# Gated cross-attention followed by a top-two mixture-of-experts feed-forward layer

A Trainium2 kernel in raw Bass, and a series of changes to it. Each change is traced through the code, then its result is given.

The first part loops over pairs of batches: SP loads rows, Vector normalizes, PE transposes and multiplies, Scalar evaluates exponentials, and the updated rows and normalized rows go to DRAM. A routing stage then builds a table of row numbers and weights per expert, with `HI` = 9 tiles per expert, the last one 51 rows long. The second part loops over 8 experts: Pool gathers rows through three buffers, PE transposes them and runs both layers in 48 steps, Scalar applies Gelu and copies the upper part of the turned rows, and Vector makes the other upper and lower parts and weighs the results. Pool adds each result tile into `out` by indirect DMA. Engines are ordered against each other by explicit semaphores, and inside the loops the thresholds are counted from the loop index.

## The inputs

The reference program's inputs, by name, type and shape:

~~~text
x: float32 [8, 512, 512]
ctx_1024: float32 [8, 512, 512]
g_xattn: float32 [1]
g_ffn: float32 [1]
L0_xattn_w_igate: float32 [4, 1536]
L0_xattn_b_igate: float32 [4]
L0_xattn_w_fgate: float32 [4, 1536]
L0_xattn_b_fgate: float32 [4]
L0_xattn_ln_weight: float32 [512]
L0_ffn_Wg: float32 [8, 512]
L0_ffn_W1: float32 [8, 512, 2048]
L0_ffn_b1: float32 [8, 2048]
L0_ffn_W2: float32 [8, 2048, 512]
L0_ffn_b2: float32 [8, 512]
~~~

## The kernel

This version passes the check below. Parts that the changes do not touch are left out, as marked.

~~~python
from contextlib import ExitStack
import concourse.bass as bass
from concourse import mybir
F32 = mybir.dt.float32
F32R = mybir.dt.float32r
I32 = mybir.dt.int32
U32 = mybir.dt.uint32
ALU = mybir.AluOpType
ACT = mybir.ActivationFunctionType
AX = mybir.AxisListType
P = 128
B, S, D = 8, 512, 512
NH = 4
DH = D // NH
ST = S // P
KT = D // P
E = 8
HID = 2048
HT = HID // P
TOK = B * S
TT = TOK // P
TOPK = 2
CAP = int(round(TOPK * TOK * 1.05 / E))
HI = -(-CAP // P)
TAIL = CAP - (HI - 1) * P
PAD = P
NQ = TOPK * TT
LN_EPS = 1e-5
NORM_EPS = 1e-6
SCORE_SCALE = float(DH) ** -0.5
VW = DH + 2
GR = 36
DROPPED = 1000.0
LOWEST = -3.0e38
class Chain:
    def __init__(self, engine, signal, turn=0, per_turn=0):
        self.engine, self.sem, self.turn, self.per_turn, self.n = engine, signal, turn, per_turn, 0
    def __call__(self, ins):
        self.n += 1
        ins.then_inc(self.sem, 1)
        self.engine.wait_ge(self.sem, self.turn * self.per_turn + self.n)
    def closed(self):
        assert self.n == self.per_turn, (self.sem, self.n)
def build(nc, x, ctx_in, g_xattn, g_ffn, w_ig, b_ig, w_fg, b_fg, ln_w, w_router, w1, b1, w2, b2, out):
    x_rows = x.rearrange("b (t p) d -> b p t d", p=P)
    ctx_rows = ctx_in.rearrange("b (t p) (h c) -> b t p h c", p=P, h=NH)
    xn_dram = nc.dram_tensor("xn_rows", (TOK + PAD, D), F32, kind="Internal").ap()
    negmax_dram = nc.dram_tensor("negmax_rows", (B, NH * S), F32, kind="Internal").ap()
    out_rows = out[0:TOK, :].rearrange("(b t p) d -> b p t d", b=B, p=P)
    xn_rows = xn_dram[0:TOK, :].rearrange("(b t p) d -> b p t d", b=B, p=P)
    stack = ExitStack()
    with stack:
        def sb(name, shape, dt=F32, where=stack):
            return where.enter_context(nc.sbuf_tensor(name, shape, dt))
        def sem(name):
            return stack.enter_context(nc.semaphore(name))
        PS = stack.enter_context(nc.psum_tensor("PS", [P, 8, 512], F32))
        ident = sb("ident", [P, P])
        b1_all = sb("b1_all", [P, E * HT])
        slot_row = sb("slot_row", [P, E * HI], I32)
        slot_weight = sb("slot_weight", [P, E * HI])
        a_mem = ExitStack()
        ones = sb("ones", [P, S], F32, a_mem)
        zeros = sb("zeros", [P, D], F32, a_mem)
        logits = sb("logits", [P, TT, E], F32, a_mem)
        gate_bias = sb("gate_bias", [GR, 1], F32, a_mem)
        tanh_x = sb("tanh_x", [P, 1], F32, a_mem)
        wrouter = sb("wrouter", [P, KT, E], F32, a_mem)
# ... lines 69 to 83 left out
        g_cum = sb("g_cum", [NH, S], F32, a_mem)
        g_max = sb("g_max", [NH, S], F32, a_mem)
        g_rows = sb("g_rows", [GR, S], F32, a_mem)
        g_neg = sb("g_neg", [NH, S], F32, a_mem)
        cols = [sb(f"cols{p}", [P, ST, GR], F32, a_mem) for p in range(2)]
        expneg = [sb(f"expneg{p}", [P, ST, NH], F32, a_mem) for p in range(2)]
        st6 = sb("st6", [P, ST * NH, 6], F32, a_mem)
        sm = sb("sm", [P, 10, ST * NH], F32, a_mem)
        wload = sb("wload", [GR, 3 * D], F32, a_mem)
        rload = sb("rload", [E, D], F32, a_mem)
        bload = sb("bload", [E * HT, P], F32, a_mem)
        iota_e = sb("iota_e", [P, NQ, E], F32, a_mem)
        iota_p = sb("iota_p", [P, P], F32, a_mem)
        token = sb("token", [P, NQ], F32, a_mem)
        upper = sb("upper", [P, P], F32, a_mem)
        prob = sb("prob", [P, TT, E], F32, a_mem)
        work = sb("work", [P, NQ, E], F32, a_mem)
        chosen = sb("chosen", [P, NQ, E], F32, a_mem)
        base = sb("base", [P, NQ, E], F32, a_mem)
        rb = sb("rb", [P, 8, NQ], F32, a_mem)
        rb_i = sb("rb_i", [P, 3, NQ], I32, a_mem)
        one_lo = sb("one_lo", [P, 4, P], F32, a_mem)
        hi_vals = sb("hi_vals", [P, 4, 2, E * HI], F32, a_mem)
        pad_row = sb("pad_row", [P, 1], F32, a_mem)
        row_f = sb("row_f", [P, E * HI], F32, a_mem)
        a_mem.close()
        w_hi = sb("w_hi", [P, HT, 2 * D], F32R)
        w_lo = sb("w_lo", [P, HT, 2 * D], F32R)
        xa = [sb(f"xa{i}", [P, KT, 512], F32R) for i in range(2)]
        xb = [sb(f"xb{i}", [P, KT, 512], F32R) for i in range(2)]
        xt = [sb(f"xt{i}", [P, KT, TAIL + 1], F32R) for i in range(2)]
        h_raw = sb("h_raw", [P, 2, 512])
        h_hi = sb("h_hi", [P, 2, 512], F32R)
        h_lo = sb("h_lo", [P, 2, 512], F32R)
        y_out = sb("y_out", [P, 3, D])
        b2_row = sb("b2_row", [P, D])
        b1_now = sb("b1_now", [P, HT])
        weight_now = sb("weight_now", [P, HI])
        rows_now = sb("rows_now", [P, HI], I32)
        rows_next = sb("rows_next", [P, 4], I32)
        raw = sb("raw", [P, 2, 2, 2 * D])
        gathered = sb("gathered", [P, 3, D])
        const_in = sem("const_in")
        pool_const = sem("pool_const")
        weights_turned = sem("weights_turned")
        consts_ready = sem("consts_ready")
        tanh_made = sem("tanh_made")
        v_setup = sem("v_setup")
        batch_in = [sem(f"batch_in{p}") for p in range(2)]
        ln_var_made = sem("ln_var_made")
        ln_seed_made = sem("ln_seed_made")
        q_made = sem("q_made")
        turn_made = sem("turn_made")
        turn_copied = sem("turn_copied")
        gates_made = sem("gates_made")
        gates_taken = sem("gates_taken")
        abs_made = sem("abs_made")
        softplus_made = sem("softplus_made")
        negrow_made = sem("negrow_made")
        negrow_out = sem("negrow_out")
        negmax_in = [sem(f"negmax_in{p}") for p in range(2)]
        gate_rows_made = sem("gate_rows_made")
        cols_made = sem("cols_made")
        cols_copied = sem("cols_copied")
        expneg_made = sem("expneg_made")
        decay_made = sem("decay_made")
        decay_masked = sem("decay_masked")
        scores_made = sem("scores_made")
        scored = sem("scored")
        head_summed = sem("head_summed")
        head_copied = sem("head_copied")
        x1_made = sem("x1_made")
        xn_made = sem("xn_made")
        x1_stored = sem("x1_stored")
        xn_stored = sem("xn_stored")
        logits_made = sem("logits_made")
        logits_copied = sem("logits_copied")
        v_chain = sem("v_chain")
        a_chain = sem("a_chain")
        b_chain = sem("b_chain")
        b_sub = sem("b_sub")
        b_exp = sem("b_exp")
        choice_made = sem("choice_made")
        ranks_made = sem("ranks_made")
        onehot_made = sem("onehot_made")
        onehot_used = sem("onehot_used")
# ... lines 170 to 173 left out
        w_ready = sem("w_ready")
        row_in = [sem(f"row_in{i}") for i in range(3)]
        rows_turned = sem("rows_turned")
        x_upper = sem("x_upper")
        x_ready = sem("x_ready")
        h_summed = sem("h_summed")
        h_made = sem("h_made")
        h_split = sem("h_split")
        y_step = sem("y_step")
        y_tile = sem("y_tile")
        y_taken = sem("y_taken")
        y_ready = sem("y_ready")
        y_added = sem("y_added")
        b2_in = sem("b2_in")
# ... lines 188 to 191 left out
        V, A, G, T = nc.vector, nc.scalar, nc.gpsimd, nc.tensor
        N_CONST = 11
        PAIRS = B // 2
        TURN, GATE, MISC, SCORE, HEAD = 0, 2, 3, 4, 6
# ... lines 196 to 198 left out
        YB, HB, XB = 0, 4, 6
        def small(k, n=ST):
            return sm[:, k, 0:n]
        FULL0, LAST, FULL1 = (0, 4, 512), (HI - 1, 1, TAIL), (4, 4, 512)
        CHUNKS = [FULL0, LAST, FULL1]
        STEPS = len(CHUNKS) * HT
        TURNS = [(LAST, 0)] + [(FULL1, t) for t in range(4)] + [(FULL0, t) for t in range(4)]
        xbuf = {FULL0: xa, LAST: xt, FULL1: xb}
        passed = sem("passed")
        def wait_apart(eng, signal, value):
            eng.wait_ge(signal, value)
            eng.sem_inc(passed, 1)
        block = stack.enter_context(nc.Block())
        @block.sync
        def _(sp):
            sp.wait_ge(pool_const, 1)
            sp.dma_start(wload[0:NH, :], w_fg).then_inc(const_in, 16)
            sp.dma_start(wload[32:32 + NH, :], w_ig).then_inc(const_in, 16)
            sp.dma_start(gate_bias[0:NH, :], b_fg.rearrange("(h o) -> h o", o=1)).then_inc(const_in, 16)
            sp.dma_start(gate_bias[32:32 + NH, :], b_ig.rearrange("(h o) -> h o", o=1)).then_inc(const_in, 16)
            sp.dma_start(rload[:, :], w_router).then_inc(const_in, 16)
            sp.dma_start(bload[:, :], b1.rearrange("e (j p) -> (e j) p", p=P)).then_inc(const_in, 16)
            sp.dma_start(tanh_x[:, :], g_xattn.partition_broadcast(P)).then_inc(const_in, 16)
            sp.dma_start(tanh_f[:, :], g_ffn.partition_broadcast(P)).then_inc(const_in, 16)
            sp.dma_start(gvec[:, :], ln_w.partition_broadcast(P)).then_inc(const_in, 16)
            sp.dma_start(xn_dram[TOK:TOK + PAD, :], zeros[:, :]).then_inc(const_in, 16)
            sp.dma_start(out[TOK:TOK + PAD, :], zeros[:, :]).then_inc(const_in, 16)
            with sp.Fori(0, PAIRS) as i:
                wait_apart(sp, x1_stored, i * 32)
                wait_apart(sp, head_summed, i * 8)
                for p in range(2):
                    sp.dma_start(xs[p][:, :, :], x_rows[i * 2 + p]).then_inc(batch_in[p], 16)
                    for t in range(ST):
                        sp.dma_start(vs[p][:, t, :, 0:DH], ctx_rows[i * 2 + p, t]).then_inc(batch_in[p], 16)
                for p in range(2):
                    wait_apart(sp, negrow_made, i * 2 + (p + 1))
                    sp.dma_start(negmax_dram[i * 2 + p].rearrange("(h s) -> h s", h=NH), g_neg[:, :]).then_inc(negrow_out, 16)
                    wait_apart(sp, negrow_out, i * 32 + 16 * (p + 1))
                    wait_apart(sp, decay_made, i * 8)
                    sp.dma_start(negmax[p][:, :, :].rearrange("q h s -> q (h s)"),
                                 negmax_dram[i * 2 + p].partition_broadcast(P)).then_inc(negmax_in[p], 16)
                for p in range(2):
                    wait_apart(sp, x1_made, i * 2 + (p + 1))
                    sp.dma_start(out_rows[i * 2 + p], xs[p][:, :, :]).then_inc(x1_stored, 16)
                    wait_apart(sp, xn_made, i * 2 + (p + 1))
                    sp.dma_start(xn_rows[i * 2 + p], xn[:, :, :]).then_inc(xn_stored, 16)
            def load_weights(e, g, wait):
                if wait is not None:
                    wait_apart(sp, raw_used, wait)
                for jj in range(2):
                    j = 2 * g + jj
                    sp.dma_start(raw[:, g % 2, jj, 0:D].rearrange("p (k c) -> p k c", k=KT),
                                 w1[e].rearrange("(k p) n -> p k n", p=P)[:, :, j * P:(j + 1) * P]).then_inc(raw_in[g % 2], 16)
                sp.dma_start(raw[:, g % 2, :, D:2 * D],
                             w2[e, 2 * g * P:(2 * g + 2) * P, :].rearrange("(j p) n -> p j n", p=P)).then_inc(raw_in[g % 2], 16)
            for g in range(HT // 2):
                load_weights(0, g, None if g < 2 else 2 * (g - 1))
            def load_b2(e):
                wait_apart(sp, y_taken, e * HI)
                sp.dma_start(b2_row[:, :], b2[e].partition_broadcast(P)).then_inc(b2_in, 16)
            with sp.Fori(0, E - 1) as e:
                load_b2(e)
                for g in range(HT // 2):
                    load_weights(e + 1, g, e * HT + (HT + 2 * (g - 1)))
            load_b2(E - 1)
            sp.wait_ge(y_added, 16 * HI * E)
# ... lines 265 to 268 left out
        def _(pool):
# ... lines 270 to 298 left out
            pool.wait_ge(const_in, 16 * N_CONST)
            def gather(rows, n, ring, free):
                if free is not None:
                    wait_apart(pool, rows_turned, free)
                G.indirect_dma_start(out=gathered[0:n, ring, :], out_offset=None, in_=xn_dram[:, :],
                                     in_offset=bass.IndirectOffsetOnAxis(ap=rows[0:n, :], axis=0)
                                     ).then_inc(row_in[ring], 16)
            def add_rows(e, tile, n, u):
                wait_apart(pool, y_ready, e * HI + (u + 1))
                wait_apart(pool, y_added, e * (16 * HI) + 16 * u)
                G.indirect_dma_start(out=out[:, :], out_offset=bass.IndirectOffsetOnAxis(ap=rows_now[0:n, tile:tile + 1], axis=0),
                                     in_=y_out[0:n, u % 3, :], in_offset=None, compute_op=ALU.add,
                                     bounds_check=TOK + PAD - 1, oob_is_err=True).then_inc(y_added, 16)
            for t in range(4):
                gather(slot_row[:, t:t + 1], P, t % 3, None if t < 3 else t - 2)
            def expert(e, last):
                wait_apart(pool, y_added, e * (16 * HI))
                G.tensor_copy(rows_now[:, :], slot_row[:, bass.ds(e * HI, HI)]).then_inc(rows_copied, 1)
                wait_apart(pool, rows_copied, e + 1)
                for m in range(5):
                    chunk, t = TURNS[m]
                    n = TAIL if chunk is LAST else P
                    gather(rows_now[:, chunk[0] + t:chunk[0] + t + 1], n, (4 + m) % 3, e * HI + (m + 2))
                for u in range(4):
                    add_rows(e, u, P, u)
                add_rows(e, HI - 1, TAIL, 4)
                if not last:
                    G.tensor_copy(rows_next[:, :], slot_row[:, bass.ds(e * HI + HI, 4)]).then_inc(next_copied, 1)
                    wait_apart(pool, next_copied, e + 1)
                    for m in range(5, 9):
                        gather(rows_next[:, m - 5:m - 4], P, (4 + m) % 3, e * HI + (m + 2))
                for u in range(4):
                    add_rows(e, 4 + u, P, 5 + u)
# ... lines 332 to 335 left out
        def _(pe):
            pe.wait_ge(const_in, 16 * N_CONST)
            pe.wait_ge(pool_const, 4)
            for k in range(3 * KT):
                T.transpose(PS[:, 0, k * GR:(k + 1) * GR], wload[:, k * P:(k + 1) * P], ident[0:GR, 0:GR])
            for k in range(KT):
                T.transpose(PS[:, 1, k * E:(k + 1) * E], rload[:, k * P:(k + 1) * P], ident[0:E, 0:E])
            T.transpose(PS[:, 2, 0:P], bload[:, :], ident[:, :]).then_inc(weights_turned, 1)
            pe.wait_ge(consts_ready, 1)
            with pe.Fori(0, PAIRS) as i:
                def turn(pos, wide):
                    pe.wait_ge(turn_copied, i * 24 + max(pos - 1, 0))
                    for k in range(KT):
                        ins = T.transpose(PS[:, TURN + pos % 2, k * P:(k + 1) * P], wide[k], ident[:, :])
                    ins.then_inc(turn_made, 1)
                for p in range(2):
                    for t in range(ST):
                        pe.wait_ge(q_made, i * 8 + (4 * p + t + 1))
                        turn(8 * p + t, [qn[:, t, k * P:(k + 1) * P] for k in range(KT)])
                    pe.wait_ge(batch_in[p], i * 80 + 80)
                    for t in range(ST):
                        turn(8 * p + 4 + t, [vs[p][:, t, k, 0:DH] for k in range(KT)])
                    pe.wait_ge(turn_copied, i * 24 + 8 * (p + 1))
                    pe.wait_ge(gates_taken, i * 2 + p)
                    for k in range(2 * KT):
                        src = qT[p][:, k, :] if k < KT else kT[p][:, k - KT, :]
                        ins = T.matmul(PS[0:GR, GATE, :], wgate[:, k, :], src, start=(k == 0), stop=(k == 2 * KT - 1))
                    ins.then_inc(gates_made, 1)
                for p in range(2):
                    wait_apart(pe, gate_rows_made, i * 2 + (p + 1))
                    wait_apart(pe, cols_copied, i * 2 + p)
                    for t in range(ST):
                        ins = T.transpose(cols_ps[:, t, :], g_rows[:, t * P:(t + 1) * P], ident[0:GR, 0:GR])
                    ins.then_inc(cols_made, 1)
                def scores(n):
                    p, h = n // NH, n % NH
                    for t in range(ST):
                        pe.wait_ge(scored, i * 32 + max(4 * n + t - 1, 0))
                        T.matmul(PS[:, SCORE + t % 2, 0:S - t * P], kT[p][:, h, t * P:(t + 1) * P],
                                 qT[p][:, h, t * P:S], start=True, stop=True).then_inc(scores_made, 1)
                def outputs(n):
                    p, h = n // NH, n % NH
                    pe.wait_ge(head_copied, i * 8 + n)
                    for s in range(ST):
                        pe.wait_ge(scored, i * 32 + (4 * n + s + 1))
                        for t in range(s + 1):
                            ins = T.matmul(head_ps[:, s, 0:DH + 1], decay[n % 2][:, t, s * P:(s + 1) * P],
                                           vs[p][:, t, h, 0:DH + 1], start=(t == 0), stop=(t == s))
                    ins.then_inc(head_summed, 1)
# ... lines 385 to 387 left out
                        scores(n + 1)
                    outputs(n)
                    if n + 1 == NH:
                        scores(n + 1)
                for p in range(2):
                    pe.wait_ge(xn_made, i * 2 + (p + 1))
                    for t in range(ST):
                        turn(16 + 4 * p + t, [xn[:, t, k * P:(k + 1) * P] for k in range(KT)])
                    pe.wait_ge(turn_copied, i * 24 + (20 + 4 * p))
                    pe.wait_ge(logits_copied, i * 2 + p)
                    for t in range(ST):
                        for k in range(KT):
                            ins = T.matmul(logit_ps[:, t, :], kT[p][:, k, t * P:(t + 1) * P], wrouter[:, k, :],
                                           start=(k == 0), stop=(k == KT - 1))
                    ins.then_inc(logits_made, 1)
            pe.wait_ge(choice_made, 1)
            flat = chosen[:, :, :].rearrange("p q e -> p (q e)")
            T.matmul(PS[:, 0, :], upper[:, :], flat, start=True, stop=True)
            T.matmul(PS[:, 1, :], ones[:, 0:P], flat, start=True, stop=True).then_inc(ranks_made, 1)
            for q in range(NQ):
                pe.wait_ge(onehot_made, q + 1)
                T.matmul(PS[:, 2, 0:2 * E * HI], one_lo[:, q % 4, :], hi_vals[:, q % 4, :, :].rearrange("p a h -> p (a h)"),
                         start=(q == 0), stop=(q == NQ - 1)).then_inc(onehot_used, 1)
            def turn_rows(chunk, t, bank, ring, landed, copied):
                n = TAIL if chunk is LAST else P
                wait_apart(pe, row_in[ring], landed)
                if copied is not None:
                    wait_apart(pe, x_ready, copied)
                for k in range(KT):
                    ins = T.transpose(PS[:, XB + bank, k * P:k * P + n], gathered[0:n, ring, k * P:(k + 1) * P], ident[0:n, 0:n])
                ins.then_inc(rows_turned, 1)
            def wait_step(eng, e, n):
                c, j = divmod(n, HT)
                if j == HT - 1:
                    eng.wait_ge(y_tile, e * HI + (4, 5, 9)[c])
                else:
                    eng.wait_ge(y_step, e * (3 * (HT - 1)) + (c * (HT - 1) + j + 1))
            pe.wait_ge(table_made, 2)
            for t in range(4):
                turn_rows(FULL0, t, t % 2, t % 3, 16 * (t // 3 + 1), None if t < 2 else t - 1)
            def expert(e, last):
                def first_layer(n):
                    chunk, j = CHUNKS[n // HT], n % HT
                    width = chunk[2] + chunk[2] % 2
                    if j == 0:
                        pe.wait_ge(x_ready, e * HI + (4, 5, 9)[n // HT])
                    pe.wait_ge(w_ready, e * (2 * HT) + (2 * j + 2))
                    if n >= 2:
                        pe.wait_ge(h_made, e * STEPS + (n - 1))
                    xh, xl = xbuf[chunk]
                    for k in range(KT):
                        for a, (w, v) in enumerate(((w_hi, xh), (w_hi, xl), (w_lo, xh))):
                            ins = T.matmul(PS[:, HB + n % 2, 0:width], w[:, j, k * P:(k + 1) * P], v[:, k, 0:width],
                                           start=(k == 0 and a == 0), stop=(k == KT - 1 and a == 2))
                    ins.then_inc(h_summed, 1)
                def second_layer(n):
                    chunk, j = CHUNKS[n // HT], n % HT
                    pe.wait_ge(h_split, e * (2 * STEPS) + (2 * n + 2))
                    for t in range(chunk[1]):
                        m = min(P, chunk[2] - t * P)
                        if j == 0:
                            pe.wait_ge(y_taken, e * HI + {0: 0, 1: 1, 2: 5}[n // HT])
                        for a, (h, w) in enumerate(((h_hi, w_hi), (h_hi, w_lo), (h_lo, w_hi))):
                            ins = T.matmul(PS[0:m, YB + t, :], h[:, n % 2, t * P:t * P + m], w[:, j, D:2 * D],
                                           start=(j == 0 and a == 0), stop=(j == HT - 1 and a == 2))
                        if j == HT - 1:
                            ins.then_inc(y_tile, 1)
                    if j < HT - 1:
                        ins.then_inc(y_step, 1)
                turn_at = {5: 0, 7: 1, 9: 2, 11: 3, 13: 4}
                if not last:
                    turn_at.update({2 * HT + 2: 5, 2 * HT + 4: 6, 2 * HT + 6: 7, 2 * HT + 8: 8})
                first_layer(0)
                for n in range(STEPS):
                    if n + 1 < STEPS:
                        first_layer(n + 1)
                    if n in turn_at:
                        m = turn_at[n]
                        chunk, t = TURNS[m]
                        turn_rows(chunk, t, m % 2, (4 + m) % 3, e * (16 * 3) + 16 * ((4 + m) // 3 + 1), e * HI + (4 + max(m - 1, 0)))
                    second_layer(n)
            with pe.Fori(0, E - 1) as e:
                expert(e, False)
            expert(E - 1, True)
        @block.scalar
        def _(act):
            act.wait_ge(const_in, 16 * N_CONST)
            A.activation(tanh_x[:, :], tanh_x[:, :], ACT.Tanh)
            A.activation(tanh_f[:, :], tanh_f[:, :], ACT.Tanh).then_inc(tanh_made, 1)
            with act.Fori(0, PAIRS) as i:
                chain = Chain(act, a_chain, i, 8)
                def seed(pos):
                    act.wait_ge(ln_var_made, i * 6 + (pos + 1))
                    chain(A.activation(small(3, ST * NH), small(2, ST * NH), ACT.Ln))
                    A.activation(small(3, ST * NH), small(3, ST * NH), ACT.Exp, scale=-0.5).then_inc(ln_seed_made, 1)
                def copy_turn(pos, dst):
                    act.wait_ge(turn_made, i * 24 + (pos + 1))
                    A.copy(dst, PS[:, TURN + pos % 2, :].rearrange("p (k c) -> p k c", k=KT)).then_inc(turn_copied, 1)
                def exponentials(n):
                    p, h = n // NH, n % NH
                    if h == 0:
                        act.wait_ge(cols_copied, i * 2 + (p + 1))
                        act.wait_ge(negmax_in[p], i * 16 + 16)
                    act.wait_ge(head_summed, i * 8 + max(n - 1, 0))
                    for t in range(ST):
                        ins = A.activation(decay[n % 2][:, t, t * P:S], negmax[p][:, h, t * P:S], ACT.Exp,
                                           bias=cols[p][:, t, h:h + 1])
                    ins.then_inc(decay_made, 1)
                def copy_head(n):
                    act.wait_ge(head_summed, i * 8 + (n + 1))
                    if n % NH == 0:
                        act.wait_ge(x1_made, i * 2 + n // NH)
                    A.copy(heads[:, :, n % NH, 0:DH + 1], head_ps[:, :, 0:DH + 1]).then_inc(head_copied, 1)
                seed(0)
                seed(1)
                for p in range(2):
                    for t in range(2 * ST):
                        dst = qT[p] if t < ST else kT[p]
                        copy_turn(8 * p + t, dst[:, :, (t % ST) * P:(t % ST + 1) * P])
                for p in range(2):
                    act.wait_ge(abs_made, i * 2 + (p + 1))
                    chain(A.activation(g_t[:, :], g_t[:, :], ACT.Exp, scale=-1.0))
                    A.activation(g_t[:, :], g_t[:, :], ACT.Ln, bias=1.0).then_inc(softplus_made, 1)
                    act.wait_ge(cols_copied, i * 2 + (p + 1))
                    A.activation(expneg[p][:, :, :], cols[p][:, :, 32:32 + NH], ACT.Exp).then_inc(expneg_made, 1)
                for n in range(2 * NH):
                    exponentials(n)
                    if n > 0:
                        copy_head(n - 1)
                    if n == NH:
                        seed(2)
                        seed(3)
                copy_head(2 * NH - 1)
                for t in range(ST):
                    copy_turn(16 + t, kT[0][:, :, t * P:(t + 1) * P])
                seed(4)
                seed(5)
                for t in range(ST):
                    copy_turn(20 + t, kT[1][:, :, t * P:(t + 1) * P])
                assert chain.n == 8, chain.n
            act.wait_ge(b_sub, 1)
            A.activation(prob[:, :, :], prob[:, :, :], ACT.Exp).then_inc(b_exp, 1)
            def upper_x(chunk, t, bank, turned):
                n = TAIL if chunk is LAST else P
                act.wait_ge(rows_turned, turned)
                A.copy(xbuf[chunk][0][:, :, t * P:t * P + n],
                       PS[:, XB + bank, :].rearrange("p (k c) -> p k c", k=KT)[:, :, 0:n]).then_inc(x_upper, 1)
            act.wait_ge(table_made, 2)
            for t in range(4):
                upper_x(FULL0, t, t % 2, t + 1)
            def expert(e, last):
                act.wait_ge(h_made, e * STEPS)
                A.copy(b1_now[:, :], b1_all[:, bass.ds(e * HT, HT)]).then_inc(b1_copied, 1)
                act.wait_ge(b1_copied, e + 1)
                turn_at = {5: 0, 7: 1, 9: 2, 11: 3, 13: 4}
                if not last:
                    turn_at.update({2 * HT + 2: 5, 2 * HT + 4: 6, 2 * HT + 6: 7, 2 * HT + 8: 8})
                for n in range(STEPS):
                    chunk = CHUNKS[n // HT]
                    act.wait_ge(h_summed, e * STEPS + (n + 1))
                    if n >= 2:
                        act.wait_ge(h_split, e * (2 * STEPS) + 2 * (n - 1))
                    A.activation(h_raw[:, n % 2, 0:chunk[2]], PS[:, HB + n % 2, 0:chunk[2]], ACT.Gelu,
                                 bias=b1_now[:, n % HT:n % HT + 1]).then_inc(h_made, 1)
                    if n in turn_at:
                        m = turn_at[n]
                        upper_x(*TURNS[m], m % 2, e * HI + (4 + m + 1))
            with act.Fori(0, E - 1) as e:
                expert(e, False)
            expert(E - 1, True)
        @block.vector
        def _(dve):
            link = Chain(dve, v_setup)
            dve.wait_ge(weights_turned, 1)
            wt = PS[:, 0, 0:3 * KT * GR].rearrange("p (k g) -> p k g", g=GR)
            link(V.tensor_copy(wgate[:, :, :], wt[:, 0:2 * KT, :]))
            link(V.tensor_tensor(wgate[:, KT:2 * KT, :], wgate[:, KT:2 * KT, :], wt[:, 2 * KT:3 * KT, :], ALU.add))
# ... lines 565 to 570 left out
            V_TURN = 66
            with dve.Fori(0, PAIRS) as i:
                chain = Chain(dve, v_chain, i, V_TURN)
                def inverse_root(pos, n):
                    dve.wait_ge(ln_seed_made, i * 6 + (pos + 1))
                    chain(V.tensor_tensor(small(4, n), small(3, n), small(2, n), ALU.mult))
                    chain(V.tensor_tensor(small(4, n), small(4, n), small(3, n), ALU.mult))
                    chain(V.tensor_scalar(small(4, n), small(4, n), -0.5, 1.5, ALU.mult, ALU.add))
                    chain(V.tensor_tensor(small(3, n), small(3, n), small(4, n), ALU.mult))
                mv = sm[:, 0:2, 0:ST].rearrange("p a t -> p t a")
                def layer_norm(src, dst, pos, signal, ready):
                    for t in range(ST):
                        ins = V.bn_stats(st6[:, t, :], src[:, t, :])
# ... lines 584 to 591 left out
                    for t in range(ST):
                        ins = V.tensor_scalar(dst[:, t, :], src[:, t, :], sm[:, 0, t:t + 1], sm[:, 3, t:t + 1], ALU.subtract, ALU.mult)
                        if signal is q_made:
                            ins.then_inc(q_made, 1)
                    if signal is not q_made:
                        ins.then_inc(signal, 1)
                for p in range(2):
                    dve.wait_ge(batch_in[p], i * 80 + 80)
# ... lines 600 to 621 left out
                def weigh(n):
                    dve.wait_ge(decay_masked, i * 8 + (n + 1))
                    for t in range(ST):
                        dve.wait_ge(scores_made, i * 32 + (4 * n + t + 1))
                        d = decay[n % 2][:, t, t * P:S]
                        V.scalar_tensor_tensor(d, PS[:, SCORE + t % 2, 0:S - t * P], SCORE_SCALE, d, ALU.mult, ALU.mult)\
                            .then_inc(scored, 1)
# ... lines 629 to 676 left out
                for p in range(2):
                    dve.wait_ge(logits_made, i * 2 + (p + 1))
                    V.tensor_copy(logits[:, bass.ds(i * 8 + 4 * p, ST), :], logit_ps).then_inc(logits_copied, 1)
                assert chain.n == V_TURN, ("V_TURN", chain.n)
            link = Chain(dve, b_chain)
            top = rb[:, 0, :]
            dve.wait_ge(logits_copied, B)
            def over_e(v, n):
                return v.rearrange("p (q o) -> p q o", o=1).to_broadcast([P, n, E])
# ... lines 686 to 735 left out
            def split_weights(e, j, raw_arrived, last_use):
                g, jj = j // 2, j % 2
                if jj == 0:
                    dve.wait_ge(raw_in[g % 2], raw_arrived)
                if last_use is not None:
                    last_use()
                V.tensor_copy(w_hi[:, j, :], raw[:, g % 2, jj, :]).then_inc(w_ready, 1)
                dve.wait_ge(w_ready, e * (2 * HT) + (2 * j + 1))
                V.tensor_tensor(w_lo[:, j, :], raw[:, g % 2, jj, :], w_hi[:, j, :].bitcast(F32), ALU.subtract).then_inc(w_ready, 1)
                dve.wait_ge(w_ready, e * (2 * HT) + (2 * j + 2))
                dve.sem_inc(raw_used, 1)
            def rest_of_x(chunk, t, bank, count):
                n = TAIL if chunk is LAST else P
                hi, lo = xbuf[chunk]
                dve.wait_ge(x_upper, count)
                V.tensor_tensor(lo[:, :, t * P:t * P + n], PS[:, XB + bank, :].rearrange("p (k c) -> p k c", k=KT)[:, :, 0:n],
                                hi[:, :, t * P:t * P + n].bitcast(F32), ALU.subtract).then_inc(x_ready, 1)
            def wait_step(e, n):
                c, j = divmod(n, HT)
                if j == HT - 1:
                    dve.wait_ge(y_tile, e * HI + (4, 5, 9)[c])
                else:
                    dve.wait_ge(y_step, e * (3 * (HT - 1)) + (c * (HT - 1) + j + 1))
            dve.wait_ge(x1_stored, 16 * B)
            dve.wait_ge(xn_stored, 16 * B)
            for buf in xt:
                V.memset(buf[:, :, :].bitcast(F32), 0.0)
            for t in range(4):
                rest_of_x(FULL0, t, t % 2, t + 1)
            for j in range(HT):
                split_weights(0, j, 48 * (j // 4 + 1), None)
            def expert(e, last):
                dve.wait_ge(y_ready, e * HI)
                V.tensor_copy(weight_now[:, :], slot_weight[:, bass.ds(e * HI, HI)]).then_inc(weight_copied, 1)
                dve.wait_ge(weight_copied, e + 1)
                dve.wait_ge(rows_copied, e + 1)
                turn_at = {5: 0, 7: 1, 9: 2, 11: 3, 13: 4}
                if not last:
                    turn_at.update({2 * HT + 2: 5, 2 * HT + 4: 6, 2 * HT + 6: 7, 2 * HT + 8: 8})
                done = 0
                def split_hidden(n):
                    width = CHUNKS[n // HT][2]
                    dve.wait_ge(h_made, e * STEPS + (n + 1))
                    if n >= 2:
                        wait_step(e, n - 2)
                    V.tensor_copy(h_hi[:, n % 2, 0:width], h_raw[:, n % 2, 0:width]).then_inc(h_split, 1)
                    dve.wait_ge(h_split, e * (2 * STEPS) + (2 * n + 1))
                    V.tensor_tensor(h_lo[:, n % 2, 0:width], h_raw[:, n % 2, 0:width], h_hi[:, n % 2, 0:width].bitcast(F32),
                                    ALU.subtract).then_inc(h_split, 1)
                def take(c):
                    chunk = CHUNKS[c]
                    u0 = (0, 4, 5)[c]
                    for t in range(chunk[1]):
                        u, m = u0 + t, min(P, chunk[2] - t * P)
                        dve.wait_ge(y_tile, e * HI + (u + 1))
                        if u == 0:
                            dve.wait_ge(b2_in, e * 16 + 16)
                        if u >= 3:
                            dve.wait_ge(y_added, e * (16 * HI) + 16 * (u - 2))
                        V.tensor_tensor(y_out[0:m, u % 3, :], PS[0:m, YB + t, :], b2_row[0:m, :], ALU.add).then_inc(y_taken, 1)
                        dve.wait_ge(y_taken, e * HI + (u + 1))
                        V.tensor_scalar(y_out[0:m, u % 3, :], y_out[0:m, u % 3, :], weight_now[0:m, chunk[0] + t:chunk[0] + t + 1], None,
                                        ALU.mult).then_inc(y_ready, 1)
                for n in range(STEPS):
                    split_hidden(n)
                    if n in turn_at:
                        m = turn_at[n]
                        rest_of_x(*TURNS[m], m % 2, e * HI + (4 + m + 1))
                    if n % HT == 0 and n > 0:
                        take(n // HT - 1)
                    if not last and n >= 2 * HT + 2:
                        j = n - 2 * HT - 2
                        split_weights(e + 1, j, e * 192 + (192 + 48 * (j // 4 + 1)), lambda: wait_step(e, 2 * HT + j))
                take(2)
                if not last:
                    for j in (HT - 2, HT - 1):
                        split_weights(e + 1, j, e * 192 + (192 + 48 * (j // 4 + 1)), lambda: wait_step(e, 2 * HT + j))
# ... lines 813 to 815 left out
_INS = ['x', 'ctx_1024', 'g_xattn', 'g_ffn', 'L0_xattn_w_igate', 'L0_xattn_b_igate', 'L0_xattn_w_fgate',
        'L0_xattn_b_fgate', 'L0_xattn_ln_weight', 'L0_ffn_Wg', 'L0_ffn_W1', 'L0_ffn_b1', 'L0_ffn_W2', 'L0_ffn_b2']
def kernel(**inputs):
# ... lines 819 to 824 left out
    for name in _INS:
        a = _np.ascontiguousarray(inputs[name])
        arrays[f"in_{name}_dram"] = a
        args.append(nc.dram_tensor(f"in_{name}_dram", a.shape, _mybir.dt.from_np(a.dtype), kind="ExternalInput").ap())
    args.append(nc.dram_tensor("out_0_dram", (TOK + PAD, D), _mybir.dt.float32, kind="ExternalOutput").ap())
# ... lines 830 to 833 left out
~~~

## The check

Each version is built for the chip and then run in the instruction-level simulator with its race detector on. The run must end, and the outputs must be finite and agree with the reference within bounds. A version can fail by a data race (a PSUM bank conflict among them), a semaphore race, a deadlock, NaN or inf, wrong values, a read of memory that it has not written, or a refusal by the build. The simulator fills memory that was never written with NaN and refuses most reads of bytes that still belong to an earlier tile.

## Change 1, to the kernel above

~~~diff
--- before.py
+++ after.py
@@ -34,13 +34,13 @@
 LOWEST = -3.0e38
 class Chain:
     def __init__(self, engine, signal, turn=0, per_turn=0):
-        self.engine, self.sem, self.turn, self.per_turn, self.n = engine, signal, turn, per_turn, 0
+        self.engine, self.signal, self.turn, self.per_turn, self.n = engine, signal, turn, per_turn, 0
     def __call__(self, ins):
         self.n += 1
-        ins.then_inc(self.sem, 1)
-        self.engine.wait_ge(self.sem, self.turn * self.per_turn + self.n)
+        ins.then_inc(self.signal, 1)
+        self.engine.wait_ge(self.signal, self.turn * self.per_turn + self.n)
     def closed(self):
-        assert self.n == self.per_turn, (self.sem, self.n)
+        assert self.n == self.per_turn, (self.signal, self.n)
 def build(nc, x, ctx_in, g_xattn, g_ffn, w_ig, b_ig, w_fg, b_fg, ln_w, w_router, w1, b1, w2, b2, out):
     x_rows = x.rearrange("b (t p) d -> b p t d", p=P)
     ctx_rows = ctx_in.rearrange("b (t p) (h c) -> b t p h c", p=P, h=NH)
@@ -765,7 +765,6 @@
             for j in range(HT):
                 split_weights(0, j, 48 * (j // 4 + 1), None)
             def expert(e, last):
-                dve.wait_ge(y_ready, e * HI)
                 V.tensor_copy(weight_now[:, :], slot_weight[:, bass.ds(e * HI, HI)]).then_inc(weight_copied, 1)
                 dve.wait_ge(weight_copied, e + 1)
                 dve.wait_ge(rows_copied, e + 1)
~~~

The change renames the `Chain` attribute `sem` to `signal` and removes the Vector engine's wait on `y_ready` at the top of `expert`. Two things are to be checked: whether every use of the old attribute follows the rename, and whether the copy into `weight_now` stays ordered behind the previous expert's last `tensor_scalar` that reads it.

`Chain.__init__` stores its second argument in `self.signal`, and `__call__` and `closed` read `self.signal` in each of their uses. The printed constructions, such as `Chain(act, a_chain, i, 8)`, pass that argument by position, and the assertions outside the class read `chain.n`. The rename covers the class, and the increments and waits it emits keep their values.

`weight_now` is read by nine `V.tensor_scalar` instructions per expert, the last for `u` = 8 in `take(2)`. With `last` false, `split_weights` for `j` = 14 and 15 follows: four Vector instructions, each raising `w_ready` and each waited for. The final threshold is `(e + 1) * 32 + 32`. The count holds 32 from the prologue and 32 per expert, so all four must have completed.

The Trainium skill's TensorE page calls the Vector queue strict FIFO, so the `tensor_scalar` ahead of those four has read its operands by then. The next copy into `weight_now` stands behind that wait. Experts 0 to 6 all run this tail, and expert 0 has no earlier reader.

Verdict: it passes the check.

Result: the version passed the check.

## Change 2, to the kernel above

~~~diff
--- before.py
+++ after.py
@@ -765,7 +765,6 @@
             for j in range(HT):
                 split_weights(0, j, 48 * (j // 4 + 1), None)
             def expert(e, last):
-                dve.wait_ge(y_ready, e * HI)
                 V.tensor_copy(weight_now[:, :], slot_weight[:, bass.ds(e * HI, HI)]).then_inc(weight_copied, 1)
                 dve.wait_ge(weight_copied, e + 1)
                 dve.wait_ge(rows_copied, e + 1)
~~~

The change removes the Vector engine's wait on `y_ready` that stood before the copy into `weight_now` in `expert`. Two things are to be checked: whether the previous expert's last read of `weight_now` in `take` has completed before that copy writes it, and whether no later instruction relied on that wait for its own ordering on `y_out`.

`take(2)` ends with the `tensor_scalar` for `u` = 8, the expert's last reader of `weight_now`. `split_weights` for `j` = 14 and 15 comes next in Vector's stream, four instructions each followed by its own `w_ready` wait. The last threshold, `(e + 1) * 32 + 32`, equals all increments so far, so those four have completed. Vector's queue is strict FIFO, so the `tensor_scalar` in front of them has finished reading before the next expert's copy writes.

The next expert's `take(0)` writes `y_out` slots 0, 1 and 2 without a `y_added` wait, because that wait stands under `if u >= 3`. The earlier readers of those slots are Pool's `add_rows` for `u` = 6, 7 and 8. Vector still runs `dve.wait_ge(rows_copied, e + 1)` first. Pool raises `rows_copied` only behind `wait_apart(pool, y_added, e * (16 * HI))`, which is 144 per earlier expert, or nine adds of 16. Each add also waited for its own `y_ready`. The earlier writes and reads of `y_out` are therefore finished through `rows_copied` alone.

Verdict: it passes the check.

Result: the version passed the check.

## Change 3, on top of change 1

~~~diff
--- before.py
+++ after.py
@@ -536,7 +536,6 @@
             for t in range(4):
                 upper_x(FULL0, t, t % 2, t + 1)
             def expert(e, last):
-                act.wait_ge(h_made, e * STEPS)
                 A.copy(b1_now[:, :], b1_all[:, bass.ds(e * HT, HT)]).then_inc(b1_copied, 1)
                 act.wait_ge(b1_copied, e + 1)
                 turn_at = {5: 0, 7: 1, 9: 2, 11: 3, 13: 4}
@@ -765,6 +764,7 @@
             for j in range(HT):
                 split_weights(0, j, 48 * (j // 4 + 1), None)
             def expert(e, last):
+                dve.wait_ge(y_ready, e * HI)
                 V.tensor_copy(weight_now[:, :], slot_weight[:, bass.ds(e * HI, HI)]).then_inc(weight_copied, 1)
                 dve.wait_ge(weight_copied, e + 1)
                 dve.wait_ge(rows_copied, e + 1)
~~~

The change removes the Scalar engine's wait on `h_made` before the copy into `b1_now` and puts back the Vector engine's wait on `y_ready` before the copy into `weight_now`. Two things are to be checked: whether `y_ready` reaches `e * HI` before each expert begins, and whether the previous expert's last Gelu has finished reading `b1_now` before the copy overwrites it.

Vector raises `y_ready` once per tile in `take`: four in `take(0)`, one in `take(1)`, four in `take(2)`, which is `HI` = 9 per expert. All nine precede the next expert's top in Vector's own stream, so `dve.wait_ge(y_ready, e * HI)` is met by earlier work, and it covers every reader of `weight_now`.

`A.copy(b1_now[:, :], ...)` writes all 16 columns, and Gelu step `n` reads column `n % HT`. At step 47 Scalar waits for 92 `h_split` increments of this expert. Vector gives two per step, after that step's `h_made`, so Gelus 0 to 45 are proven complete. The `h_summed` wait adds nothing, since PE's `first_layer(47)` waited for 46 `h_made`.

Gelus 46 and 47, readers of columns 14 and 15, have no completion that Scalar waits for, and the next expert's copy now follows directly. The Trainium skill's ScalarE page says back-to-back ACTIVATEs overlap by about 93 ns, so queue order does not end a read. From the second expert on, the copy overwrites `b1_now` unordered against Gelu 46 first, then Gelu 47.

Verdict: it fails with a data race.

Result: the version failed with a data race.

~~~text
RaceCondition: Single-core race (core 0)
WRITE(b1_now) without proper synchronization with prior op READ(b1_now) which is Activation instruction #392, but this WRITE is only synchronized with Activation instructions through #391.
Prior Instruction I-4780 : ACT Activation wait:S[h_split]>=R[Activation_tmp_4777] out=[dt.float32@h_raw_set:[[1024, 128], [1, 512]]] in=[dt.float32@PS_set+2048:[[4096, 128], [1, 512]], dt.float32@b1_now_set+14:[[16, 128], [1, 1]], 1, 0] func=ActivationFunctionType.Gelu  update:S[h_made]++1
Current Instruction I-4406 : ACT TensorCopy out=[dt.float32@b1_now_set:[[16, 128], [1, 16]]] in=[dt.float32@b1_all_set:R[Activation_tmp_4411][[128, 128], [1, 16]]]  update:S[b1_copied]++1
~~~
